# A change to a kernel

A Trainium2 kernel in Tile for eight cores. Each change is traced through the code before it is run; then its result is given, and at the end why.

## The inputs

From the reference program:

~~~python
kernel_name = 'mk_prb_d1_jaxref_r8_add70f'
~~~

The reference program's inputs, by name, type and shape, before any split over the cores:

~~~text
L0_attn_hidden_states: bfloat16 [4, 1024, 128]
L0_attn_W_q: bfloat16 [128, 128]
L0_attn_W_k: bfloat16 [128, 128]
L0_attn_W_v: bfloat16 [128, 128]
L0_attn_W_b: bfloat16 [128, 4]
L0_attn_conv_w_q: bfloat16 [128, 4]
L0_attn_conv_w_k: bfloat16 [128, 4]
L0_attn_conv_w_v: bfloat16 [128, 4]
L0_attn_fir_short_w: bfloat16 [4, 32, 3]
L0_attn_fir_long_w: bfloat16 [4, 32, 31]
L0_attn_W_fuse1: bfloat16 [512, 256]
L0_attn_b_fuse1: bfloat16 [256]
L0_attn_W_fuse2: bfloat16 [256, 16]
L0_attn_b_fuse2: bfloat16 [16]
L0_attn_others_log_tau: bfloat16 [4]
L0_attn_norm_w: bfloat16 [32]
L0_attn_W_o: bfloat16 [128, 128]
L0_ffn_Wgate: bfloat16 [128, 8]
L0_ffn_bgate: bfloat16 [8]
L0_ffn_W1: bfloat16 [8, 128, 256]
L0_ffn_b1: bfloat16 [8, 256]
L0_ffn_W2: bfloat16 [8, 128, 256]
L0_ffn_b2: bfloat16 [8, 256]
L0_ffn_Wg: bfloat16 [8, 256, 256]
L0_ffn_bg: bfloat16 [8, 256]
L0_ffn_Wl: bfloat16 [8, 256, 256]
L0_ffn_bl: bfloat16 [8, 256]
L0_ffn_W3: bfloat16 [8, 256, 128]
L0_ffn_b3: bfloat16 [8, 128]
~~~

## The kernel

This version passes the check below. Lines that stand in the diff are not repeated here, as marked.

~~~python
import numpy as np
import ml_dtypes
import concourse.bass as bass
import concourse.tile as tile
from concourse import mybir
from concourse.libnrt import PhysicalAddress
from concourse.replica_groups import get_dma_mask_from_physical, logical_to_physical_core_id
BF = mybir.dt.bfloat16
F32 = mybir.dt.float32
ALU = mybir.AluOpType
AF = mybir.ActivationFunctionType
AX = mybir.AxisListType
POOL = mybir.EngineType.Pool
X = "L0_attn_hidden_states"
LEVELS = (2, 4, 8, 16, 32, 64)
# ... lines 16 to 22 stand in the diff
    blocks = {}
    blocks["ident"] = (r == c) * 1.0
    low = (r == c + 1) & (c % 2 == 0)
    blocks["m2l"] = low * 1.0
    blocks["m2u"] = low.T * 1.0
    for b in LEVELS:
        same = (r // (2 * b)) == (c // (2 * b))
        blocks["mu%d" % b] = (same & ((r // b) % 2 == 0) & ((c // b) % 2 == 1)) * 1.0
    blocks["mA"] = (c >= r) * 1.0
    hb = (r // 32) == (c // 32)
    blocks["bo"] = hb * 1.0
    blocks["bo2"] = hb * 2.0
    blocks["bo32"] = hb / 32.0
    blocks["ones"] = np.ones((128, 128))
    blocks["zero"] = np.zeros((128, 128))
    names = list(blocks)
    arr = np.concatenate([blocks[n] for n in names], axis=1).astype(ml_dtypes.bfloat16)
    return names, np.ascontiguousarray(arr)
def _route(arm, rank):
    me = int(arm) % 128
    base = arm.logical - arm.logical % 8
    phys = logical_to_physical_core_id(base + rank, arm.node_id_4)
    pa = PhysicalAddress.from_phys(phys, node_id=arm.node_id_4)
    return dict(pid=pa.pnc, routing_id=pa.rid, dma_engine_mask=get_dma_mask_from_physical(me, phys))
def kernel(tc, ins, outs):
    nc = tc.nc
    V, S, G, PE, SP = nc.vector, nc.scalar, nc.gpsimd, nc.tensor, nc.sync
    I = {k[3:]: v for k, v in ins.items()}
    x = ins[X]
    out = outs[0]
# ... lines 53 to 59 stand in the diff
        cp = es.enter_context(tc.tile_pool(name="cp", bufs=1))
        wp = es.enter_context(tc.tile_pool(name="wp", bufs=2))
        psA = es.enter_context(tc.tile_pool(name="psA", bufs=4, space=bass.MemoryType.PSUM))
        psF = es.enter_context(tc.tile_pool(name="psF", bufs=3, space=bass.MemoryType.PSUM))
        psO = es.enter_context(tc.tile_pool(name="psO", bufs=1, space=bass.MemoryType.PSUM))
        dp = es.enter_context(tc.tile_pool(name="dp", bufs=1, space=bass.MemoryType.DRAM))
        def ct(name, shape, dt=BF):
# ... lines 67 to 97 stand in the diff
        SP.dma_start(out=wgate[:], in_=I["ffn_Wgate"][:, :])
        bgate = ct("bgate", [128, 8])
        SP.dma_start(out=bgate[:], in_=I["ffn_bgate"][:].partition_broadcast(128))
        fsw = ct("fsw", [128, 3])
# ... lines 102 to 111 stand in the diff
        Wl = ct("Wl", [128, 8, 2, 256])
        W3 = ct("W3", [128, 8, 2, 128])
        b3 = ct("b3", [8, 128])
        wf1 = ct("wf1", [128, 4, 256])
        wf2 = ct("wf2", [128, 2, 16])
        bf2 = ct("bf2", [128, 16])
# ... lines 118 to 183 stand in the diff
            V.tensor_mul(wf[:, i], wqkv[:, i, :].unsqueeze(1).to_broadcast([128, 4, 128]),
                         cw[:, i, :].rearrange("p (c j) -> p j c", j=4))
        kT = ct("kT", [128, N])
        qT = ct("qT", [128, N])
        vT = ct("vT", [128, 32 + N])
        for i, dst in ((1, kT[:]), (0, qT[:]), (2, vT[:, 32:])):
            p = pa()
            for j in range(4):
                PE.matmul(p[:], lhsT=wf[:, i, j], rhs=xnT[:, HALO - 3 + j:HALO - 3 + j + N], start=(j == 0), stop=(j == 3))
            S.activation(dst, p[:], AF.Silu)
        p = pa()
        for j in range(4):
            PE.matmul(p[:, 0:32], lhsT=wf[:, 2, j], rhs=xnT[:, HALO - 35 + j:HALO - 3 + j], start=(j == 0), stop=(j == 3))
        S.activation(vT[:, 0:32], p[:, 0:32], AF.Silu)
        wbr = ct("wbr", [128, 4, 32])
        V.tensor_copy(wbr[:], wb[:].unsqueeze(2).to_broadcast([128, 4, 32]))
        p = pa()
        PE.matmul(p[:], lhsT=wbr[:].rearrange("p h c -> p (h c)"), rhs=xo, start=True, stop=True)
        sb = ct("sb", [128, N])
        thb = ct("thb", [128, N], F32)
        S.activation(thb[:], p[:], AF.Tanh, scale=0.5)
        V.tensor_scalar(thb[:], thb[:], 1.0, 1e-18, ALU.add, ALU.max)
        S.activation(thb[:], thb[:], AF.Ln)
# ... lines 207 to 214 stand in the diff
        rk = ct("rk", [128, N])
        rq = ct("rq", [128, N])
        p = pa()
        PE.matmul(p[:], lhsT=C["bo2"], rhs=sqk[:], start=True, stop=True)
        tmp_rk = ct("tmp_rk", [128, N], F32)
        rsqrt(rk[:], p[:], 1, tmp_rk[:])
        V.tensor_mul(rk[:], rk[:], sb[:])
        V.tensor_mul(kp[:], kT[:], rk[:])
        p = pa()
# ... lines 224 to 233 stand in the diff
            return ap.unsqueeze(1).to_broadcast([128, 4, ap.shape[-1]])
        def halves(ap, b, which):
            return ap.rearrange("p t (n two b) -> p t n two b", two=2, b=b)[:, :, :, which, :]
# ... lines 237 to 242 stand in the diff
            for t in range(4):
# ... lines 244 to 256 stand in the diff
            for t in range(4):
                PE.transpose(p[:, t * 128:(t + 1) * 128], src[:, t * 128:(t + 1) * 128], ident)
# ... lines 259 to 317 stand in the diff
        for t in range(4):
            PE.matmul(p[:, t * 128:(t + 1) * 128], lhsT=Wn[:, t], rhs=Kt[:, t], start=True, stop=False)
            PE.matmul(p[:, t * 128:(t + 1) * 128], lhsT=ident, rhs=ident, start=False, stop=True)
        V.tensor_mul(Gt[:], p[:].rearrange("p (t j) -> p t j", t=4), bct(C["bo"]))
        p = pa()
        for t in range(4):
            PE.matmul(p[:, t * 128:(t + 1) * 128], lhsT=Kt[:, t], rhs=Ud[:, t], start=True, stop=True)
        V.tensor_mul(Nt[:], p[:].rearrange("p (t j) -> p t j", t=4), bct(C["bo"]))
        SPt = [None]
        xs = ct("SP1", [128, 256])
# ... lines 328 to 334 stand in the diff
            xs2 = ct("SP%d" % (t + 1), [128, 256])
            p = pa()
            PE.matmul(p[:, 0:w], lhsT=Gt[:, t], rhs=SPt[t][:, 0:w], start=True, stop=True)
            V.tensor_add(xs2[:, 0:128], p[:, 0:128], Nt[:, t])
            if t < 3:
                S.copy(xs2[:, 128:256], p[:, 128:256])
            SPt.append(xs2)
        Send = SPt[4][:, 0:128]
        for arm in tc.SwitchCoreId([POOL], n=128):
            rank = arm.logical % 8
            if rank % 2 == 0:
                r = _route(arm, rank + 1)
                ccm.remote_dma(recvS[:], Send, remote_sem=semS, **r)
            else:
                src = logical_to_physical_core_id(arm.logical - 1, arm.node_id_4)
                ne = bin(get_dma_mask_from_physical(src, int(arm) % 128)).count("1")
                ccm.wait_inc(semS, ne, acquire=[recvS[:]])
        qt = ct("qt", [128, N])
        p = pa()
        for t in range(4):
            for h in range(4):
# ... lines 356 to 362 stand in the diff
        S.copy(qp[:, 128:512], p[:, 128:512])
        pd = pa()
        PE.matmul(pd[:], lhsT=C["zero"], rhs=qn[:], start=True, stop=False, skip_group_check=True)
        for t in range(4):
            ts = slice(128 * t, 128 * t + 128)
            for h in range(4):
                PE.matmul(pd[32 * h:32 * h + 32, ts], lhsT=Ud[:, t, 32 * h:32 * h + 32], rhs=AT[:, h, t], start=False, stop=False, tile_position=(0, 32 * h), skip_group_check=True)
            if t:
                PE.matmul(pd[:, ts], lhsT=SPt[t][:, 0:128], rhs=qt[:, ts], start=False, stop=False, skip_group_check=True)
# ... lines 372 to 377 stand in the diff
            V.tensor_scalar(dg[:, j], ident, sc, None, ALU.mult)
        fl = ct("fl", [128, N])
        fs = ct("fs", [128, N])
        p = pf()
        for j in range(3):
            PE.matmul(p[:], lhsT=dg[:, 31 + j], rhs=vT[:, 32 - 2 + j:32 - 2 + j + N], start=(j == 0), stop=(j == 2))
        S.copy(fs[:], p[:])
        p = pf()
# ... lines 386 to 395 stand in the diff
            for k, r in enumerate((xo, fs[:], fl[:], dT[:])):
                PE.matmul(p[:], lhsT=wf1[:, k, f * 128:(f + 1) * 128], rhs=r, start=(k == 0), stop=(k == 3))
            S.activation(hid[:, f], p[:], AF.Gelu, bias=bT[:, 64 + f:65 + f])
        p = pa()
        for t in range(4):
            for f in range(2):
                PE.matmul(p[:, t * 16:(t + 1) * 16], lhsT=hid[:, f, t * 128:(t + 1) * 128], rhs=wf2[:, f], start=(f == 0), stop=(f == 1))
        lg = ct("lg", [128, 4, 4, 4], F32)
        V.tensor_add(lg[:].rearrange("p t h j -> p t (h j)"), p[:, 0:64].rearrange("p (t c) -> p t c", t=4), bct(bf2[:]))
        zt = ct("zt", [128, 16, 4], F32)
        lgv = lg[:].rearrange("p t h j -> p (t h) j")
        V.tensor_mul(zt[:, :, 0:3].rearrange("p (t h) j -> p t h j", t=4), lg[:, :, :, 0:3],
                     itau[:].unsqueeze(1).unsqueeze(3).to_broadcast([128, 4, 4, 3]))
        mx = ct("mx", [128, 16], F32)
        V.tensor_reduce(mx[:], zt[:, :, 0:3], axis=AX.X, op=ALU.max)
        V.tensor_tensor(zt[:, :, 0:3], zt[:, :, 0:3], mx[:].unsqueeze(2).to_broadcast([128, 16, 3]), ALU.subtract)
        V.tensor_copy(zt[:, :, 3:4], lgv[:, :, 3:4])
        th = ct("th", [128, 16, 4], F32)
        S.activation(th[:], zt[:], AF.Tanh, scale=0.5)
        den = ct("den", [128, 16, 3], F32)
        ex = ct("ex", [128, 16, 3], F32)
        V.tensor_scalar(den[:], th[:, :, 0:3], -1.0, 1.0, ALU.mult, ALU.add)
        V.reciprocal(den[:], den[:])
        V.scalar_tensor_tensor(ex[:], th[:, :, 0:3], 1.0, den[:], ALU.add, ALU.mult)
        sm = ct("sm", [128, 16], F32)
        V.tensor_reduce(sm[:], ex[:], axis=AX.X, op=ALU.add)
        pr = ct("pr", [128, 16], F32)
        V.tensor_scalar(pr[:], th[:, :, 3], 0.5, 0.5, ALU.mult, ALU.add)
        pv_ = ct("pv_", [128, 16], F32)
        V.tensor_scalar(pv_[:], pr[:], 0.09, 0.9, ALU.mult, ALU.add)
        V.tensor_mul(pv_[:], pv_[:], pr[:])
        wgt = ct("wgt", [128, 16], F32)
        V.tensor_scalar(wgt[:], pv_[:], -1.0, 1.0, ALU.mult, ALU.add)
        V.reciprocal(sm[:], sm[:])
        V.tensor_mul(wgt[:], wgt[:], sm[:])
        pp = ct("pp", [128, 16, 4])
        V.tensor_mul(pp[:, :, 0:3], ex[:], wgt[:].unsqueeze(2).to_broadcast([128, 16, 3]))
# ... lines 433 to 439 stand in the diff
            for t in range(4):
                PE.matmul(p[:, t * 128:(t + 1) * 128], lhsT=ppr[:, j, t].rearrange("p h c -> p (h c)"), rhs=ident, start=True, stop=True)
            V.tensor_mul(acc[:, j], src, p[:])
        o = ct("o", [128, N])
        V.tensor_add(acc[:, 0], acc[:, 0], acc[:, 1])
# ... lines 445 to 451 stand in the diff
        tmp_orn = ct("tmp_orn", [128, N], F32)
        rsqrt(orn[:], p[:], 0, tmp_orn[:])
        on = ct("on", [128, N])
        V.tensor_mul(on[:], o[:], orn[:])
        nwf = ct("nwf", [128, 1], F32)
# ... lines 457 to 538 stand in the diff
        for arm in tc.SwitchCoreId([POOL], n=128):
            rank = arm.logical % 8
            if rank:
                ccm.remote_dma(recv[:, rank, :], out_sb[:].rearrange("p t d -> p (t d)"), remote_sem=semO, **_route(arm, 0))
            else:
                tot = 0
                for r in range(1, 8):
                    src = logical_to_physical_core_id(arm.logical + r, arm.node_id_4)
                    tot += bin(get_dma_mask_from_physical(src, int(arm) % 128)).count("1")
                ccm.wait_inc(semO, tot, acquire=[recv[:]])
        of = out[:, :, :].rearrange("b s d -> (b s) d").rearrange("(r p t) d -> p r (t d)", r=8, t=4)
        SP.dma_start(out=of[:, 0, :], in_=out_sb[:].rearrange("p t d -> p (t d)"))
        SP.dma_start(out=of[:, 1:8, :], in_=recv[:, 1:8, :])
~~~

## The check

Each version is built for the chip and then run in the instruction-level simulator with its race detector on. The run must end, and the outputs must be finite and agree with the reference within bounds. A version can fail by a data race, a semaphore race, a deadlock, NaN or inf, wrong values, a read of memory that it has not written, or a refusal by the build. The simulator fills memory that was never written with NaN and refuses most reads of bytes that still belong to an earlier tile. Tile gives a tile its slot at its first write; tiles of one tag take their slots in the order in which the code first writes them, while other ready work may be reordered; a deadlock over slots is found when the kernel is built.

## Change 1, to the kernel above

~~~diff
--- before.py
+++ after.py
@@ -16,7 +16,7 @@
 HALO = 64
 N = 512
 def input_shard_spec():
-    return {X: (("core_a", "core_b"), None, None)}
+    return {X: (("core_a", "core_b"), "hbm", None)}
 def _consts():
     i = np.arange(128)
     r, c = i[:, None], i[None, :]
@@ -53,7 +53,6 @@
     names, arr = _consts()
     NCONST = arr.shape[1]
     cdram = nc.inline_tensor(arr, name="kconsts")
-    hdram = nc.inline_tensor(np.repeat(np.arange(2, dtype=np.float32)[:, None], 128, axis=1).reshape(256, 1), name="khalf")
     from contextlib import ExitStack
     es = ExitStack()
     with es:
@@ -67,31 +66,40 @@
             return cp.tile(shape, dt, name=name)
         def pa(dt=F32):
             return psA.tile([128, 512], dt, name="pa", tag="pa")
-        def pf():
-            return psF.tile([128, 512], F32, name="pf", tag="pf")
-        half = SP.partition_id() % 2
+        def py_():
+            return pa()[:, 0:256]
+        def pf(dt=F32):
+            return psF.tile([128, 512], dt, name="pf", tag="pf")
+        x_h = ct("x_h", [HALO, 128])
+        x_snd = ct("x_snd", [HALO, 128])
+        recvS = ct("recvS", [128, 128])
+        recv = ct("recv", [128, 8, 512])
+        out_sb = ct("out_sb", [128, 4, 128])
+        x_tm = ct("x_tm", [128, 4, 128])
+        SP.dma_start(out=x_tm[:], in_=x[0].rearrange("(p t) d -> p t d", t=4))
+        S.dma_start(out=x_snd[:], in_=x[0, 512 - HALO:512, :])
+        G.memset(x_h[:].bitcast(F32), 0.0)
+        G.memset(recvS[:].bitcast(F32), 0.0)
+        ccm = es.enter_context(tc.collective(replica_groups=[list(range(8))], shared_outs=[x_h[:], recvS[:], recv[:]], sems=3))
+        semH, semS, semO = ccm.sems
         epsb = ct("epsb", [128, 4], F32)
         for i, v in enumerate((1e-5, 2e-6, 1e-6, 0.0)):
             V.memset(epsb[:, i:i + 1], v)
+        S.preload_act_table_set("natural_log_exp_and_others")
         def rsqrt(dst, src, ei, tmp):
             n = src.shape[0]
             S.activation(tmp, src, AF.Ln, bias=epsb[0:n, ei:ei + 1])
-            S.activation(dst, tmp, AF.Exp, scale=-0.5)
-        x_tm = ct("x_tm", [128, 4, 128])
-        x_h = ct("x_h", [HALO, 128])
-        hmask = ct("hmask", [128, 1], F32)
-        SP.dma_start(out=x_tm[:], in_=x[0, bass.ds(half * 512, 512), :].rearrange("(p t) d -> p t d", t=4))
-        SP.dma_start(out=x_h[:], in_=x[0, 512 - HALO:512, :])
+            return S.activation(dst, tmp, AF.Exp, scale=-0.5)
         cb = ct("cb", [128, NCONST])
-        S.dma_start(out=cb[:], in_=cdram[:, :])
+        SP.dma_start(out=cb[:], in_=cdram[:, :])
         C = {n: cb[:, i * 128:(i + 1) * 128] for i, n in enumerate(names)}
-        SP.dma_start(out=hmask[:], in_=hdram[bass.ds(half * 128, 128), :])
         ident = C["ident"]
         wqkv = ct("wqkv", [128, 3, 128])
         cw = ct("cw", [128, 3, 512])
-        for i, (w, c) in enumerate((("attn_W_q", "attn_conv_w_q"), ("attn_W_k", "attn_conv_w_k"), ("attn_W_v", "attn_conv_w_v"))):
+        ld = ((0, "attn_W_q", "attn_conv_w_q"), (1, "attn_W_k", "attn_conv_w_k"), (2, "attn_W_v", "attn_conv_w_v"))
+        for i, w, c in (ld[1], ld[0], ld[2]):
             SP.dma_start(out=wqkv[:, i, :], in_=I[w][:, :])
-            S.dma_start(out=cw[:, i, :], in_=I[c][:, :].rearrange("c j -> (c j)").partition_broadcast(128))
+            G.dma_start(out=cw[:, i, :], in_=I[c][:, :].rearrange("c j -> (c j)").partition_broadcast(128))
         wb = ct("wb", [128, 4])
         SP.dma_start(out=wb[:], in_=I["attn_W_b"][:, :])
         wgate = ct("wgate", [128, 8])
@@ -102,10 +110,6 @@
         flw = ct("flw", [128, 31])
         SP.dma_start(out=fsw[:], in_=I["attn_fir_short_w"][:, :, :].rearrange("h c j -> (h c) j"))
         SP.dma_start(out=flw[:], in_=I["attn_fir_long_w"][:, :, :].rearrange("h c j -> (h c) j"))
-        brow = ct("brow", [66, 128])
-        for i, n in enumerate(("b1", "b2", "bg", "bl")):
-            SP.dma_start(out=brow[16 * i:16 * i + 16, :], in_=I["ffn_" + n][:, :].rearrange("e (k f) -> (e k) f", f=128))
-        SP.dma_start(out=brow[64:66, :], in_=I["attn_b_fuse1"][:].rearrange("(k f) -> k f", f=128))
         W1 = ct("W1", [128, 8, 256])
         W2 = ct("W2", [128, 8, 256])
         Wg = ct("Wg", [128, 8, 2, 256])
@@ -118,66 +122,62 @@
         ltau = ct("ltau", [128, 4])
         nw = ct("nw", [128, 1])
         wo = ct("wo", [128, 128])
+        brow = ct("brow", [66, 128])
         def load_ffn(lo, hi):
             SP.dma_start(out=W1[:, lo:hi], in_=I["ffn_W1"][lo:hi].rearrange("e h f -> h e f"))
             SP.dma_start(out=W2[:, lo:hi], in_=I["ffn_W2"][lo:hi].rearrange("e h f -> h e f"))
-            for e in range(lo, hi):
-                SP.dma_start(out=Wg[:, e], in_=I["ffn_Wg"][e].rearrange("(k h) f -> h k f", h=128))
-                SP.dma_start(out=Wl[:, e], in_=I["ffn_Wl"][e].rearrange("(k h) f -> h k f", h=128))
-                SP.dma_start(out=W3[:, e], in_=I["ffn_W3"][e].rearrange("(k h) f -> h k f", h=128))
-        load_ffn(0, 1)
-        SP.dma_start(out=b3[:], in_=I["ffn_b3"][:, :])
+            for Wt, n in ((Wg, "Wg"), (Wl, "Wl"), (W3, "W3")):
+                SP.dma_start(out=Wt[:, lo:hi].rearrange("h e k f -> h (e k) f"), in_=I["ffn_" + n][lo:hi].rearrange("e (k h) f -> h (e k) f", h=128))
+        for i, n in enumerate(("b1", "b2", "bg", "bl")):
+            SP.dma_start(out=brow[16 * i:16 * i + 16, :], in_=I["ffn_" + n][:, :].rearrange("e (k f) -> (e k) f", f=128))
+        SP.dma_start(out=brow[64:66, :], in_=I["attn_b_fuse1"][:].rearrange("(k f) -> k f", f=128))
+        SP.dma_start(out=ltau[:], in_=I["attn_others_log_tau"][:].partition_broadcast(128))
+        load_ffn(0, 2)
         SP.dma_start(out=wf1[:], in_=I["attn_W_fuse1"][:, :].rearrange("(k p) f -> p k f", p=128))
         SP.dma_start(out=wf2[:], in_=I["attn_W_fuse2"][:, :].rearrange("(k p) f -> p k f", p=128))
         SP.dma_start(out=bf2[:], in_=I["attn_b_fuse2"][:].partition_broadcast(128))
-        SP.dma_start(out=ltau[:], in_=I["attn_others_log_tau"][:].partition_broadcast(128))
+        load_ffn(2, 5)
         for h in range(4):
             SP.dma_start(out=nw[32 * h:32 * h + 32, :], in_=I["attn_norm_w"][:].rearrange("(c o) -> c o", o=1))
         SP.dma_start(out=wo[:], in_=I["attn_W_o"][:, :])
-        load_ffn(1, 4)
-        load_ffn(4, 8)
-        recvS = ct("recvS", [128, 128])
-        G.memset(recvS[:].bitcast(F32), 0.0)
-        recv = ct("recv", [128, 8, 512])
-        G.memset(recv[:].bitcast(F32), 0.0)
-        out_sb = ct("out_sb", [128, 4, 128])
-        ccm = es.enter_context(tc.collective(replica_groups=[list(range(8))], shared_outs=[recvS[:], recv[:]], sems=2))
-        semS, semO = ccm.sems
+        SP.dma_start(out=b3[:], in_=I["ffn_b3"][:, :])
+        load_ffn(5, 8)
+        for arm in tc.SwitchCoreId([POOL], n=128):
+            rank = arm.logical % 8
+            if rank % 2 == 0:
+                ccm.remote_dma(x_h[:], x_snd[:], remote_sem=semH, **_route(arm, rank + 1))
+            else:
+                src = logical_to_physical_core_id(arm.logical - 1, arm.node_id_4)
+                ne = bin(get_dma_mask_from_physical(src, int(arm) % 128)).count("1")
+                ccm.wait_inc(semH, ne, acquire=[x_h[:]])
         Uo = ct("Uo", [128, 6, 4, 4, 128])
         G.memset(Uo[:].bitcast(F32), 0.0)
         Yb = ct("Yb", [128, 5, 4, 4, 128])
         G.memset(Yb[:].bitcast(F32), 0.0)
-        itau = ct("itau", [128, 4], F32)
-        S.activation(itau[:], ltau[:], AF.Exp, scale=-1.0)
         st = ct("st", [128, 5, 6], F32)
         mv = ct("mv", [128, 5, 2], F32)
         rstd = ct("rstd", [128, 5], F32)
-        V.bn_stats(st[0:HALO, 4], x_h[:])
-        V.bn_aggr(mv[0:HALO, 4], st[0:HALO, 4])
         for t in range(4):
             V.bn_stats(st[:, t], x_tm[:, t, :])
             V.bn_aggr(mv[:, t], st[:, t])
         lnv = ct("lnv", [128, 5], F32)
         rsqrt(rstd[:, 0:4], mv[:, 0:4, 1], 0, lnv[:, 0:4])
+        xn = ct("xn", [128, 5, 128])
+        for t in range(4):
+            V.tensor_scalar(xn[:, t], x_tm[:, t, :], mv[:, t, 0:1], rstd[:, t:t + 1], ALU.subtract, ALU.mult)
+        V.bn_stats(st[0:HALO, 4], x_h[:])
+        V.bn_aggr(mv[0:HALO, 4], st[0:HALO, 4])
         rsqrt(rstd[0:HALO, 4:5], mv[0:HALO, 4:5, 1], 0, lnv[0:HALO, 4:5])
-        V.tensor_mul(rstd[0:HALO, 4:5], rstd[0:HALO, 4:5], hmask[0:HALO, :])
-        xn = ct("xn", [128, 5, 128])
         V.tensor_scalar(xn[0:HALO, 4], x_h[:], mv[0:HALO, 4, 0:1], rstd[0:HALO, 4:5], ALU.subtract, ALU.mult)
-        for t in range(4):
-            V.tensor_scalar(xn[:, t], x_tm[:, t, :], mv[:, t, 0:1], rstd[:, t:t + 1], ALU.subtract, ALU.mult)
         xnT = ct("xnT", [128, HALO + N])
         xT = ct("xT", [128, N])
+        pn = pa(BF)
+        for t in range(4):
+            PE.transpose(pn[:, t * 128:(t + 1) * 128], xn[:, t], ident)
+        V.tensor_copy(xnT[:, HALO:].rearrange("d (p t) -> d t p", t=4), pn[:].rearrange("d (t p) -> d t p", t=4))
         ph = pa(BF)
         PE.transpose(ph[:, 0:HALO], xn[0:HALO, 4], ident[0:HALO, 0:HALO])
         V.tensor_copy(xnT[:, 0:HALO], ph[:, 0:HALO])
-        pn = pa(BF)
-        for t in range(4):
-            PE.transpose(pn[:, t * 128:(t + 1) * 128], xn[:, t], ident)
-        V.tensor_copy(xnT[:, HALO:].rearrange("d (p t) -> d t p", t=4), pn[:].rearrange("d (t p) -> d t p", t=4))
-        px = pa(BF)
-        for t in range(4):
-            PE.transpose(px[:, t * 128:(t + 1) * 128], x_tm[:, t], ident)
-        S.copy(xT[:].rearrange("d (p t) -> d t p", t=4), px[:].rearrange("d (t p) -> d t p", t=4))
         xo = xnT[:, HALO:]
         wf = ct("wf", [128, 3, 4, 128])
         for i in (1, 0, 2):
@@ -207,8 +207,8 @@
         S.activation(sb[:], thb[:], AF.Exp, scale=0.5)
         sqk = ct("sqk", [128, N])
         sqq = ct("sqq", [128, N])
-        G.tensor_mul(sqk[:], kT[:], kT[:])
-        G.tensor_mul(sqq[:], qT[:], qT[:])
+        V.tensor_mul(sqk[:], kT[:], kT[:])
+        V.tensor_mul(sqq[:], qT[:], qT[:])
         kp = ct("kp", [128, N])
         qn = ct("qn", [128, N])
         vp = ct("vp", [128, N])
@@ -224,10 +224,17 @@
         PE.matmul(p[:], lhsT=C["bo"], rhs=sqq[:], start=True, stop=True)
         tmp_rq = ct("tmp_rq", [128, N], F32)
         rsqrt(rq[:], p[:], 2, tmp_rq[:])
+        itau = ct("itau", [128, 4], F32)
+        last_exp = S.activation(itau[:], ltau[:], AF.Exp, scale=-1.0)
         V.tensor_mul(qn[:], qT[:], rq[:])
         V.tensor_mul(vp[:], vT[:, 32:], sb[:])
-        T = ct("T", [128, 4, 4, 128])
-        TT = ct("TT", [128, 4, 4, 128])
+        TTT = ct("TTT", [128, 4, 1152])
+        def Tv(h, w):
+            return TTT[:, h, 512 * w:512 * w + 512].rearrange("p (t j) -> p t j", t=4)
+        def upd(h, b):
+            q = 512 + b
+            v = TTT[:, h, 0:2 * q].rearrange("p (w q) -> p w q", w=2)[:, :, 0:512]
+            return v.rearrange("p w (n two b) -> p w n two b", two=2, b=b)[:, :, :, 0, :]
         nM = ct("nM", [128, 4, 4, 128])
         AT = ct("AT", [128, 4, 4, 128])
         def bct(ap):
@@ -237,6 +244,8 @@
         def mask_half(ap, b, which):
             m = ap.rearrange("p (n two b) -> p n two b", two=2, b=b)[:, :, which, :]
             return m.unsqueeze(1).to_broadcast([128, 4, 128 // (2 * b), b])
+        i2 = names.index("m2l")
+        m2lu = cb[:, i2 * 128:(i2 + 2) * 128]
         for h in range(4):
             hs = slice(32 * h, 32 * h + 32)
             p = pa()
@@ -244,13 +253,17 @@
                 ts = slice(128 * t, 128 * t + 128)
                 PE.matmul(p[:, ts], lhsT=kp[hs, ts], rhs=kp[hs, ts], start=True, stop=True)
             S.activation(nM[:, h].rearrange("p t j -> p (t j)"), p[:], AF.Copy, scale=-1.0)
-            G.tensor_mul(T[:, h], nM[:, h], bct(C["m2l"]))
-            G.tensor_add(T[:, h], T[:, h], bct(ident))
-            G.tensor_mul(TT[:, h], nM[:, h], bct(C["m2u"]))
-            G.tensor_add(TT[:, h], TT[:, h], bct(ident))
-            for li, b in enumerate(LEVELS):
-                eng = V if li < 2 else G
-                eng.tensor_mul(halves(Uo[:, li, h], b, 1), halves(nM[:, h], b, 1), mask_half(C["mu%d" % b], b, 1))
+            V.tensor_mul(TTT[:, h, 0:1024].rearrange("p (w t j) -> p w t j", w=2, t=4),
+                         nM[:, h].unsqueeze(1).to_broadcast([128, 2, 4, 128]),
+                         m2lu.rearrange("p (w j) -> p w j", w=2).unsqueeze(2).to_broadcast([128, 2, 4, 128]))
+            V.tensor_add(TTT[:, h, 0:1024].rearrange("p (n j) -> p n j", n=8), TTT[:, h, 0:1024].rearrange("p (n j) -> p n j", n=8),
+                         ident.unsqueeze(1).to_broadcast([128, 8, 128]))
+            for li, b in enumerate(LEVELS[:3]):
+                V.tensor_mul(halves(Uo[:, li, h], b, 1), halves(nM[:, h], b, 1), mask_half(C["mu%d" % b], b, 1))
+        for li, b in enumerate(LEVELS):
+            if li >= 3:
+                for h in range(4):
+                    G.tensor_mul(halves(Uo[:, li, h], b, 1), halves(nM[:, h], b, 1), mask_half(C["mu%d" % b], b, 1))
         B = ct("B", [128, 4, 4, 64])
         for src, o in ((kp, 32), (vp, 0)):
             p = pa(BF)
@@ -259,59 +272,57 @@
             S.copy(B[:, :, :, o:o + 32], p[:].rearrange("p (t h d) -> p t h d", t=4, h=4))
         Kt = ct("Kt", [128, 4, 128])
         G.tensor_copy(Kt[:].rearrange("p t (h d) -> p t h d", h=4), B[:, :, :, 32:64])
+        def two(ap, b, which):
+            return ap.rearrange("p (n two b) -> p n two b", two=2, b=b)[:, :, which, :]
         for li, b in enumerate(LEVELS[:5]):
             last = b == 32
             for h in range(4):
-                py = pa()
-                yv = py[:, 0:256].rearrange("p (t n b) -> p t n b", t=4, b=b)
+                py = py_()
+                yv = py[:].rearrange("p (t n b) -> p t n b", t=4, b=b)
                 for t in range(4):
-                    PE.matmul(yv[:, t], lhsT=Uo[:, li, h, t], rhs=T[:, h, t].rearrange("p (n two b) -> p n two b", two=2, b=b)[:, :, 0, :], start=True, stop=True)
+                    PE.matmul(yv[:, t], lhsT=Uo[:, li, h, t], rhs=two(Tv(h, 0)[:, t], b, 0), start=True, stop=True)
                 Y = Yb[:, li, h]
                 S.copy(halves(Y, b, 0), yv)
-                if not last:
-                    px_ = pa()
-                    xv = px_[:, 0:256].rearrange("p (t n b) -> p t n b", t=4, b=b)
-                    for t in range(4):
-                        PE.matmul(xv[:, t], lhsT=TT[:, h, t], rhs=Y[:, t].rearrange("p (n two b) -> p n two b", two=2, b=b)[:, :, 0, :], start=True, stop=True)
                 pz = pa()
-                zv = pz[:, 0:256].rearrange("p (t n b) -> p t n b", t=4, b=b)
+                pv = pz[:].rearrange("p (w t n b) -> p w t n b", w=2, t=4, b=b)
                 for t in range(4):
-                    PE.matmul(zv[:, t], lhsT=Y[:, t], rhs=TT[:, h, t].rearrange("p (n two b) -> p n two b", two=2, b=b)[:, :, 1, :], start=True, stop=True)
-                if not last:
-                    V.tensor_add(halves(T[:, h], b, 0), halves(T[:, h], b, 0), xv)
-                V.tensor_add(halves(TT[:, h], b, 1), halves(TT[:, h], b, 1), zv)
-        for h in range(4):
-            hs = slice(32 * h, 32 * h + 32)
-            p = pa()
-            for t in range(4):
-                ts = slice(128 * t, 128 * t + 128)
-                PE.matmul(p[:, ts], lhsT=kp[hs, ts], rhs=qn[hs, ts], start=True, stop=True)
-            V.tensor_mul(AT[:, h], p[:].rearrange("p (t j) -> p t j", t=4), bct(C["mA"]))
+                    if not last:
+                        PE.matmul(pv[:, 0, t], lhsT=Tv(h, 1)[:, t], rhs=two(Y[:, t], b, 0), start=True, stop=True)
+                    PE.matmul(pv[:, 1, t], lhsT=Y[:, t], rhs=two(Tv(h, 1)[:, t], b, 1), start=True, stop=True)
+                if last:
+                    V.tensor_add(halves(Tv(h, 1), b, 1), halves(Tv(h, 1), b, 1), pv[:, 1])
+                else:
+                    u = upd(h, b)
+                    V.tensor_add(u, u, pz[:].rearrange("p (w n b) -> p w n b", w=2, b=b))
         Ysb = ct("Ysb", [128, 4, 4, 64])
         R = ct("R", [128, 4, 4, 64])
         Ud = ct("Ud", [128, 4, 128])
         Wn = ct("Wn", [128, 4, 128])
-        for tp in range(2):
-            t0 = 2 * tp
-            py = pa()
-            pv = py[:].rearrange("p (t h d) -> p t h d", t=2, h=4)
-            for t in range(2):
-                for h in range(4):
-                    PE.matmul(pv[:, t, h], lhsT=TT[:, h, t0 + t], rhs=B[:, t0 + t, h], start=True, stop=True)
-            S.copy(Ysb[:, t0:t0 + 2], pv)
+        for h in range(4):
+            hs = slice(32 * h, 32 * h + 32)
+            py = py_()
+            pv = py[:].rearrange("p (t d) -> p t d", t=4)
+            for t in range(4):
+                PE.matmul(pv[:, t], lhsT=Tv(h, 1)[:, t], rhs=B[:, t, h], start=True, stop=True)
+            S.copy(Ysb[:, h], pv)
             pz = pa()
-            zv = pz[:].rearrange("p (t h d) -> p t h d", t=2, h=4)
-            for t in range(2):
-                for h in range(4):
-                    PE.matmul(zv[:, t, h], lhsT=Uo[:, 5, h, t0 + t], rhs=Ysb[:, t0 + t, h], start=True, stop=True)
-            V.tensor_add(R[:, t0:t0 + 2], B[:, t0:t0 + 2], zv)
+            zv = pz[:, 0:256].rearrange("p (t d) -> p t d", t=4)
+            for t in range(4):
+                PE.matmul(zv[:, t], lhsT=Uo[:, 5, h, t], rhs=Ysb[:, h, t], start=True, stop=True)
+            V.tensor_add(R[:, h], B[:, :, h], zv)
             pu = pa()
-            uv = pu[:].rearrange("p (t h d) -> p t h d", t=2, h=4)
-            for t in range(2):
-                for h in range(4):
-                    PE.matmul(uv[:, t, h], lhsT=TT[:, h, t0 + t], rhs=R[:, t0 + t, h], start=True, stop=True)
-            V.tensor_copy(Ud[:, t0:t0 + 2].rearrange("p t (h d) -> p t h d", h=4), uv[:, :, :, 0:32])
-            S.activation(Wn[:, t0:t0 + 2].rearrange("p t (h d) -> p t h d", h=4), uv[:, :, :, 32:64], AF.Copy, scale=-1.0)
+            uv = pu[:, 0:256].rearrange("p (t d) -> p t d", t=4)
+            for t in range(4):
+                PE.matmul(uv[:, t], lhsT=Tv(h, 1)[:, t], rhs=R[:, h, t], start=True, stop=True)
+            V.tensor_copy(Ud[:, :, hs], uv[:, :, 0:32])
+            S.activation(Wn[:, :, hs], uv[:, :, 32:64], AF.Copy, scale=-1.0)
+        for h in range(4):
+            hs = slice(32 * h, 32 * h + 32)
+            p = pa()
+            for t in range(4):
+                ts = slice(128 * t, 128 * t + 128)
+                PE.matmul(p[:, ts], lhsT=kp[hs, ts], rhs=qn[hs, ts], start=True, stop=True)
+            V.tensor_mul(AT[:, h], p[:].rearrange("p (t j) -> p t j", t=4), bct(C["mA"]))
         Gt = ct("Gt", [128, 4, 128])
         Nt = ct("Nt", [128, 4, 128])
         p = pa()
@@ -328,7 +339,7 @@
         p = pa()
         PE.matmul(p[:, 0:128], lhsT=Gt[:, 0], rhs=ident, start=True, stop=True)
         S.copy(xs[:, 128:256], p[:, 0:128])
-        G.tensor_copy(xs[:, 0:128], Nt[:, 0])
+        V.tensor_copy(xs[:, 0:128], Nt[:, 0])
         SPt.append(xs)
         for t in range(1, 4):
             w = 256 if t < 3 else 128
@@ -356,7 +367,7 @@
                 PE.matmul(p[32 * h:32 * h + 32, t * 128:(t + 1) * 128], lhsT=Wn[:, t, 32 * h:32 * h + 32], rhs=AT[:, h, t], start=True, stop=True, tile_position=(0, 32 * h))
         V.tensor_add(qt[:], qn[:], p[:])
         qp = ct("qp", [128, N])
-        G.tensor_copy(qp[:, 0:128], qt[:, 0:128])
+        V.tensor_copy(qp[:, 0:128], qt[:, 0:128])
         p = pa()
         for t in range(1, 4):
             PE.matmul(p[:, t * 128:(t + 1) * 128], lhsT=SPt[t][:, 128:256], rhs=qt[:, t * 128:(t + 1) * 128], start=True, stop=True)
@@ -372,6 +383,59 @@
         PE.matmul(pd[:], lhsT=recvS[:], rhs=qp[:], start=False, stop=True, skip_group_check=True)
         dT = ct("dT", [128, N])
         S.activation(dT[:], pd[:], AF.Copy, scale=float(2.0 ** -0.5))
+        bT = ct("bT", [128, 66], F32)
+        p = pf(BF)
+        PE.transpose(p[:, 0:66], brow[:], ident[0:66, 0:66])
+        V.tensor_copy(bT[:], p[:, 0:66])
+        po = psO.tile([128, 512], F32, name="po", tag="po")
+        PE.matmul(po[:], lhsT=C["zero"], rhs=xo, start=True, stop=False, skip_group_check=True)
+        def tok(ap, t):
+            return ap.rearrange("c (p t) -> c t p", t=4)[:, t, :]
+        px = pf(BF)
+        for t in range(4):
+            PE.transpose(px[:, t * 128:(t + 1) * 128], x_tm[:, t], ident)
+        S.copy(xT[:].rearrange("d (p t) -> d t p", t=4), px[:].rearrange("d (t p) -> d t p", t=4))
+        p = pf()
+        for t in range(4):
+            PE.matmul(p[:, t * 8:(t + 1) * 8], lhsT=tok(xT[:], t), rhs=wgate[:], start=True, stop=True)
+        p2 = pf()
+        PE.matmul(p2[:, 0:8], lhsT=C["ones"], rhs=wgate[:], start=True, stop=True)
+        csg = ct("csg", [128, 8], F32)
+        V.tensor_copy(csg[:], p2[:, 0:8])
+        bgf = ct("bgf", [128, 8], F32)
+        V.tensor_copy(bgf[:], bgate[:])
+        gt = ct("gt", [128, 4, 8], F32)
+        V.tensor_mul(gt[:], csg[:].unsqueeze(1).to_broadcast([128, 4, 8]), mv[:, 0:4, 0:1].to_broadcast([128, 4, 8]))
+        V.tensor_tensor(gt[:], p[:, 0:32].rearrange("p (t e) -> p t e", t=4), gt[:], ALU.subtract)
+        V.tensor_mul(gt[:], gt[:], rstd[:, 0:4].unsqueeze(2).to_broadcast([128, 4, 8]))
+        V.tensor_add(gt[:], gt[:], bgf[:].unsqueeze(1).to_broadcast([128, 4, 8]))
+        m8 = ct("m8", [128, 4, 8], F32)
+        for t in range(4):
+            V.max(m8[:, t], gt[:, t])
+        dd = ct("dd", [128, 4], F32)
+        V.tensor_tensor(dd[:], m8[:, :, 0], m8[:, :, 1], ALU.subtract)
+        S.activation(dd[:], dd[:], AF.Tanh, scale=0.5)
+        w2 = ct("w2", [128, 4], F32)
+        V.tensor_scalar(w2[:], dd[:], -0.5, 0.5, ALU.mult, ALU.add)
+        g1 = ct("g1", [128, 4, 8], F32)
+        g2 = ct("g2", [128, 4, 8], F32)
+        V.tensor_tensor(g1[:], gt[:], m8[:, :, 0:1].to_broadcast([128, 4, 8]), ALU.is_ge)
+        V.tensor_tensor(g2[:], gt[:], m8[:, :, 1:2].to_broadcast([128, 4, 8]), ALU.is_ge)
+        V.tensor_mul(g1[:], g1[:], dd[:].unsqueeze(2).to_broadcast([128, 4, 8]))
+        V.tensor_mul(g2[:], g2[:], w2[:].unsqueeze(2).to_broadcast([128, 4, 8]))
+        comb = ct("comb", [128, 4, 8])
+        V.tensor_add(comb[:], g1[:], g2[:])
+        combT = ct("combT", [8, N])
+        p = pf(BF)
+        for t in range(4):
+            PE.transpose(p[0:8, t * 128:(t + 1) * 128], comb[:, t], ident)
+        V.tensor_copy(combT[:].rearrange("e (p t) -> e t p", t=4), p[0:8, :].rearrange("e (t p) -> e t p", t=4))
+        cdr = dp.tile([8, N], BF, name="cdr")
+        SP.dma_start(out=cdr[:, :], in_=combT[:])
+        cbc = ct("cbc", [128, 8, N])
+        SP.dma_start(out=cbc[:], in_=cdr[:, :].partition_broadcast(128))
+        for t in range(4):
+            PE.matmul(po[:, t * 128:(t + 1) * 128], lhsT=tok(combT[:], t), rhs=b3[:], start=False, stop=False, skip_group_check=True)
         dg = ct("dg", [128, 34, 128])
         for j in range(34):
             sc = flw[:, j:j + 1] if j < 31 else fsw[:, j - 31:j - 30]
@@ -386,10 +450,6 @@
         for j in range(31):
             PE.matmul(p[:], lhsT=dg[:, j], rhs=vT[:, 2 + j:2 + j + N], start=(j == 0), stop=(j == 30))
         S.copy(fl[:], p[:])
-        bT = ct("bT", [128, 66], F32)
-        p = pa(BF)
-        PE.transpose(p[:, 0:66], brow[:], ident[0:66, 0:66])
-        V.tensor_copy(bT[:], p[:, 0:66])
         hid = ct("hid", [128, 2, N])
         for f in range(2):
             p = pa()
@@ -433,7 +493,7 @@
         V.tensor_copy(pp[:, :, 3], pv_[:])
         ppr = ct("ppr", [128, 4, 4, 4, 32])
         for j in range(4):
-            G.tensor_copy(ppr[:, j].rearrange("p t h c -> p (t h) c"), pp[:, :, j].unsqueeze(2).to_broadcast([128, 16, 32]))
+            V.tensor_copy(ppr[:, j].rearrange("p t h c -> p (t h) c"), pp[:, :, j].unsqueeze(2).to_broadcast([128, 16, 32]))
         acc = ct("acc", [128, 4, N])
         for j, src in enumerate((fs[:], fl[:], dT[:], vT[:, 32:])):
             p = pa()
@@ -445,7 +505,7 @@
         V.tensor_add(acc[:, 2], acc[:, 2], acc[:, 3])
         V.tensor_add(o[:], acc[:, 0], acc[:, 2])
         osq = ct("osq", [128, N])
-        G.tensor_mul(osq[:], o[:], o[:])
+        V.tensor_mul(osq[:], o[:], o[:])
         p = pa()
         PE.matmul(p[:], lhsT=C["bo32"], rhs=osq[:], start=True, stop=True)
         orn = ct("orn", [128, N])
@@ -457,82 +517,38 @@
         V.tensor_copy(nwf[:], nw[:])
         won = ct("won", [128, 128])
         V.tensor_scalar(won[:], wo[:], nwf[:], None, ALU.mult)
-        po = psO.tile([128, 512], F32, name="po", tag="po")
-        PE.matmul(po[:], lhsT=C["zero"], rhs=xo, start=True, stop=False, skip_group_check=True)
-        def tok(ap, t):
-            return ap.rearrange("c (p t) -> c t p", t=4)[:, t, :]
-        p = pa()
-        for t in range(4):
-            PE.matmul(p[:, t * 8:(t + 1) * 8], lhsT=tok(xT[:], t), rhs=wgate[:], start=True, stop=True)
-        p2 = pa()
-        PE.matmul(p2[:, 0:8], lhsT=C["ones"], rhs=wgate[:], start=True, stop=True)
-        csg = ct("csg", [128, 8], F32)
-        V.tensor_copy(csg[:], p2[:, 0:8])
-        bgf = ct("bgf", [128, 8], F32)
-        V.tensor_copy(bgf[:], bgate[:])
-        gt = ct("gt", [128, 4, 8], F32)
-        V.tensor_mul(gt[:], csg[:].unsqueeze(1).to_broadcast([128, 4, 8]), mv[:, 0:4, 0:1].to_broadcast([128, 4, 8]))
-        V.tensor_tensor(gt[:], p[:, 0:32].rearrange("p (t e) -> p t e", t=4), gt[:], ALU.subtract)
-        V.tensor_mul(gt[:], gt[:], rstd[:, 0:4].unsqueeze(2).to_broadcast([128, 4, 8]))
-        V.tensor_add(gt[:], gt[:], bgf[:].unsqueeze(1).to_broadcast([128, 4, 8]))
-        m8 = ct("m8", [128, 4, 8], F32)
-        for t in range(4):
-            V.max(m8[:, t], gt[:, t])
-        dd = ct("dd", [128, 4], F32)
-        V.tensor_tensor(dd[:], m8[:, :, 0], m8[:, :, 1], ALU.subtract)
-        S.activation(dd[:], dd[:], AF.Tanh, scale=0.5)
-        w2 = ct("w2", [128, 4], F32)
-        V.tensor_scalar(w2[:], dd[:], -0.5, 0.5, ALU.mult, ALU.add)
-        g1 = ct("g1", [128, 4, 8], F32)
-        g2 = ct("g2", [128, 4, 8], F32)
-        V.tensor_tensor(g1[:], gt[:], m8[:, :, 0:1].to_broadcast([128, 4, 8]), ALU.is_ge)
-        V.tensor_tensor(g2[:], gt[:], m8[:, :, 1:2].to_broadcast([128, 4, 8]), ALU.is_ge)
-        V.tensor_mul(g1[:], g1[:], dd[:].unsqueeze(2).to_broadcast([128, 4, 8]))
-        V.tensor_mul(g2[:], g2[:], w2[:].unsqueeze(2).to_broadcast([128, 4, 8]))
-        comb = ct("comb", [128, 4, 8])
-        V.tensor_add(comb[:], g1[:], g2[:])
-        combT = ct("combT", [8, N])
-        p = pa(BF)
-        for t in range(4):
-            PE.transpose(p[0:8, t * 128:(t + 1) * 128], comb[:, t], ident)
-        V.tensor_copy(combT[:].rearrange("e (p t) -> e t p", t=4), p[0:8, :].rearrange("e (t p) -> e t p", t=4))
-        cdr = dp.tile([8, N], BF, name="cdr")
-        S.dma_start(out=cdr[:, :], in_=combT[:])
-        cbc = ct("cbc", [128, 8, N])
-        S.dma_start(out=cbc[:], in_=cdr[:, :].partition_broadcast(128))
-        for t in range(4):
-            PE.matmul(po[:, t * 128:(t + 1) * 128], lhsT=tok(combT[:], t), rhs=b3[:], start=False, stop=False, skip_group_check=True)
         def bias(i, e, f):
             c = 16 * i + 2 * e + f
             return bT[:, c:c + 1]
-        for e in range(8):
-            z = wp.tile([128, 2, N], BF, name="z")
-            oo = wp.tile([128, 2, N], BF, name="oo")
-            for f in range(2):
-                fsl = slice(f * 128, (f + 1) * 128)
-                p1 = pf()
-                PE.matmul(p1[:], lhsT=W1[:, e, fsl], rhs=xo, start=True, stop=True)
-                x1 = wp.tile([128, N], BF, name="x1")
-                S.activation(x1[:], p1[:], AF.Identity, bias=bias(0, e, f))
-                p2 = pf()
-                PE.matmul(p2[:], lhsT=W2[:, e, fsl], rhs=xo, start=True, stop=True)
-                V.scalar_tensor_tensor(z[:, f], p2[:], bias(1, e, f), x1[:], ALU.add, ALU.mult)
-            for f in range(2):
-                fsl = slice(f * 128, (f + 1) * 128)
-                p1 = pf()
-                for k in range(2):
-                    PE.matmul(p1[:], lhsT=Wg[:, e, k, fsl], rhs=z[:, k], start=(k == 0), stop=(k == 1))
-                sg = wp.tile([128, N], BF, name="sg")
-                S.activation(sg[:], p1[:], AF.Silu, bias=bias(2, e, f))
-                sc = wp.tile([128, N], BF, name="sc")
-                G.tensor_mul(sc[:], sg[:], cbc[:, e])
-                p2 = pf()
-                for k in range(2):
-                    PE.matmul(p2[:], lhsT=Wl[:, e, k, fsl], rhs=z[:, k], start=(k == 0), stop=(k == 1))
-                V.scalar_tensor_tensor(oo[:, f], p2[:], bias(3, e, f), sc[:], ALU.add, ALU.mult)
-            for t in range(4):
+        with tc.issue_after(last_exp.ins):
+            for e in range(8):
+                z = wp.tile([128, 2, N], BF, name="z")
+                oo = wp.tile([128, 2, N], BF, name="oo")
                 for f in range(2):
-                    PE.matmul(po[:, t * 128:(t + 1) * 128], lhsT=tok(oo[:, f], t), rhs=W3[:, e, f], start=False, stop=False, skip_group_check=True)
+                    fsl = slice(f * 128, (f + 1) * 128)
+                    p1 = pf()
+                    PE.matmul(p1[:], lhsT=W1[:, e, fsl], rhs=xo, start=True, stop=True)
+                    x1 = wp.tile([128, N], BF, name="x1")
+                    S.activation(x1[:], p1[:], AF.Identity, bias=bias(0, e, f))
+                    p2 = pf()
+                    PE.matmul(p2[:], lhsT=W2[:, e, fsl], rhs=xo, start=True, stop=True)
+                    V.scalar_tensor_tensor(z[:, f], p2[:], bias(1, e, f), x1[:], ALU.add, ALU.mult)
+                for f in range(2):
+                    fsl = slice(f * 128, (f + 1) * 128)
+                    p1 = pf()
+                    for k in range(2):
+                        PE.matmul(p1[:], lhsT=Wg[:, e, k, fsl], rhs=z[:, k], start=(k == 0), stop=(k == 1))
+                    sg = wp.tile([128, N], BF, name="sg")
+                    S.activation(sg[:], p1[:], AF.Silu, bias=bias(2, e, f))
+                    sc = wp.tile([128, N], BF, name="sc")
+                    G.tensor_mul(sc[:], sg[:], cbc[:, e])
+                    p2 = pf()
+                    for k in range(2):
+                        PE.matmul(p2[:], lhsT=Wl[:, e, k, fsl], rhs=z[:, k], start=(k == 0), stop=(k == 1))
+                    V.scalar_tensor_tensor(oo[:, f], p2[:], bias(3, e, f), sc[:], ALU.add, ALU.mult)
+                for t in range(4):
+                    for f in range(2):
+                        PE.matmul(po[:, t * 128:(t + 1) * 128], lhsT=tok(oo[:, f], t), rhs=W3[:, e, f], start=False, stop=False, skip_group_check=True)
         for t in range(4):
             PE.matmul(po[:, t * 128:(t + 1) * 128], lhsT=tok(on[:], t), rhs=won[:], start=False, stop=(t == 3), skip_group_check=True)
         V.tensor_add(out_sb[:].rearrange("p t d -> p (t d)"), x_tm[:].rearrange("p t d -> p (t d)"), po[:])
~~~

### Trace

1. The diff, hunk by hunk.
- `input_shard_spec`: the sequence axis of `x` is now sharded over "hbm"; `khalf`, `half` and `hmask` go.
- Prologue: `py_`, `pf(dt)` and `x_snd` are new. `x_h`, `recvS`, `recv`, `out_sb` and `x_tm` move up. The memset of `recv` goes, and `x_h` becomes a shared output with `semH`.
- Loads: `cw` moves to Pool, `cb` to SP, and `load_ffn` issues one DMA per weight.
- A new Pool switch sends the halo. The order of norms and transposes changes.
- `T` and `TT` merge into `TTT`. `Uo` masks split by level. `upd` merges two updates; the last solve goes per head.
- Several Pool ops move to Vector. The gate block, `bT` and `px`, using `pf`, and `po` move up.
- The expert loop sits inside `tc.issue_after(last_exp.ins)`.

2. Sharding. The old read was `half * 512`, length 512; the new one is `x[0]`, 512 rows if "hbm" halves 1024. The even rank holds the first half. Its `x_snd` is local rows 448..511, the rows that `x_h` loaded before. Whether "hbm" pairs with logical rank parity is not printed in the diff, but the old `partition_id() % 2` and `rank % 2` already had to agree.

3. Halo on both parities. Does an even rank get the old masked value? `G.memset(x_h[:].bitcast(F32), 0.0)` gives mean 0 and variance 0. `rsqrt` uses bias 1e-5, so rstd is about 316 and (0 - 0) * 316 = 0. Formerly rstd was multiplied by zero, giving the same result. Odd ranks acquire `x_h` through `ccm.wait_inc(semH, ne, acquire=[x_h[:]])`, traced before `V.bn_stats(st[0:HALO, 4], x_h[:])`.

4. Can the peer's halo land before the memset? The memset is traced before `tc.collective(... shared_outs=[x_h[:], ...])`, and peers wait for a collective's ready signals. `recvS` uses the same form. `semH`, `semS` and `semO` each have one use, so no increment of one meets another's wait. Rank 0's arm sends and has no `wait_inc` on `semH`; rank 1's has one. No core-to-core cycle forms: 0→1, 2→3, 4→5, 6→7.

5. `recv`. Who writes it now? Rank 0 receives slots 1..7 from ranks 1..7, and the acquire precedes the final DMA. Slot 0 is never read. Ranks 1..7 have no local writer of `recv`, yet `SP.dma_start(out=of[:, 1:8, :], in_=recv[:, 1:8, :])` runs on every core, so those ranks copy NaN into their own `out`. Does this reach a checked result? The old version left zeros in seven eighths of those outputs and put the own shard in slot 0, which cannot match the reference on ranks 1..7. Value comparison therefore rests on rank 0. Whether finiteness is tested on the other ranks' buffers, or on a DMA in passing, is not printed. The suspicion stays open. The bytes belong to no earlier tile, since `cp` has one buffer per name.

6. Weight DMAs. `Wg` is [128, 8, 2, 256]: e step 512, k step 256, so (e k) merges. On the DRAM side k steps 128 rows and e 256 rows, which also merges. `W3` has steps 256 and 128. The ranges 0..2, 2..5, 5..8 cover all eight experts. `brow` fills rows 0..63 and 64..65.

7. `TTT` build. `names` begins ident, m2l, m2u, so `m2lu` is blocks 1 and 2. Output [128, 2, 4, 128] takes nM broadcast over w and masks broadcast over t. w = 0 is T, w = 1 is TT. The identity is added to eight blocks. Three free dims already occur in `halves` operands.

8. `upd`. b = 2: q = 514, v takes 0..511 and 514..1025; half 0 of w = 1 starts at 514, 518, ..., last 1022..1023. That is half 1 of TT. b = 8: starts 520, 536, ..., last 1016..1023. b = 16: starts 528, last 1008..1023. The slice ends at 1056, below 1152. Does the view touch unwritten bytes 1024 and up? The retained half ends at 1023, so it does not.

9. Level loop. `pz` holds w = 0 in columns 0..255 and w = 1 in 256..511, 2 KiB, one bank. Each matmul is start and stop on its own 64 columns, so clearing the bank's bits harms no accumulation, as the Trainium skill's PSUM page says for groups that do not accumulate. Both products are read from TT and `Y` before `V.tensor_add(u, u, ...)`. For b = 32, w = 0 is neither written nor read; only `pv[:, 1]` is added.

10. Final solve. For h = 0..3, `py` is four 64-column products with `rhs=B[:, t, h]`. `Ysb[:, h]` and `R[:, h]` are [128, 4, 64] against `B[:, :, h]`. `Ud[:, :, hs]` gets 32 columns per t. The same equations as the old per-t pairs. `py_()` yields a view, then `py[:]` re-slices it whole; the shape stays [128, 256].

11. `Uo` split. Levels 0..2 come from Vector, 3..5 from Pool, all after the Pool memset by tile dependencies. Level 5 is read in the solve as before. No PSUM operand reaches Pool.

12. PSUM. 4 + 3 + 1 banks remain. In the gate, `p` and `p2` are two live `pf` tiles out of three; `px` and the `bT` tile are released by their copies. `po` is alone in its bank and its zero matmul precedes the `b3` terms. Could FFN tiles hold slots that `last_exp` needs? `last_exp` reads only `ltau`, which an early SP DMA writes, so Scalar's FFN work waits on nothing behind it. FIR tiles take `pf` slots ahead of experts and need only `vT` and `dg`. No cycle.

13. DRAM bounce. `cdr` is written and then read from SP; Tile orders the two through the tile's dependency.

14. Space. TTT is 9216 bytes against 8192, plus 256 for `x_snd`, less 4 for `hmask`. Growth is about 1.3 KiB, and the large visible tiles leave room.

15. Weighing. The index, shape and slot checks closed. The riskiest new access is the final read of unwritten `recv` on ranks 1..7. For rank 0 it is closed by `ccm.wait_inc(semO, tot, acquire=[recv[:]])`; for the rest it is harmless only if their outputs are unchecked, which the old zeros suggest. The forecast is a pass, with NaN as the main alternative.

Verdict before the run: it passes the check (chance of passing: 62 in 100).

### Result

The version read memory that it had not written, or went out of bounds.

~~~text
concourse.bass_interp.WorkerFailure: Worker process crashed during simulation: 2 (exit code 1), 3 (exit code 1), 4 (exit code 1), 5 (exit code 1), 6 (exit code 1), 7 (exit code 1), 8 (exit code 1)
Worker 2 raised RuntimeError: Attempt to read data for sbuf tensor recv_114 (id: 9) accessed memory that's uninitialized
(The other workers' errors are in this exception's `raised`, and on stderr.)
~~~

## Trying a fix

Step 5 found this fault and left it open: change 1 dropped the zero fill of `recv`. The message names `recv_114` in worker 2, and workers 2 to 8 failed, likely ranks 1..7. The fill must return before `tc.collective`, ahead of any peer's write.

~~~diff
--- before.py
+++ after.py
@@ -81,4 +81,5 @@
         G.memset(x_h[:].bitcast(F32), 0.0)
         G.memset(recvS[:].bitcast(F32), 0.0)
+        G.memset(recv[:].bitcast(F32), 0.0)
         ccm = es.enter_context(tc.collective(replica_groups=[list(range(8))], shared_outs=[x_h[:], recvS[:], recv[:]], sems=3))
         semH, semS, semO = ccm.sems
~~~

Every rank now has a local write of all of `recv` before the final DMA reads slots 1..7, and rank 0 still acquires its peers' data. The fill precedes the collective, as those of `x_h` and `recvS` do, so it cannot meet a remote write. It adds no space or count. The final read may have failed early on seven workers, so a wrong value or a race elsewhere could still have been hidden. Chance of passing: 86 in 100.

The patched version passed the check.

The run confirms that filling all of `recv` before the collective removes the refused read, and that no other failure was hidden behind it in this check; the patched version was not run on a chip. The patch cures the fault but gives up the change's removal of that fill. It makes the bytes that ranks 1 to 7 copy defined zeros; it does not make their outputs the full result. Slot 0 is never read, so a fill of slots 1 to 7 would likely do; no run tested that.

## Why change 1 failed

The check's own text decides: a version can fail by a read of memory that it has not written, and this `dma_start` from never-written bytes of `recv` does, whatever the output is used for. Before the change, the local fill gave every core defined bytes, though only rank 0 receives into `recv`. On a chip the failing version's copy would carry leftover SBUF bytes into the outputs of ranks 1 to 7, never the full result, with no hang; only the checker objects, as far as the code shows (not run).

The trace in hindsight. Step 5 found the exact read, then asked whether those outputs are compared or tested for finiteness. That was the wrong question, since the read itself fails. The step's remark that the bytes belong to no earlier tile closed only the other half of the rule. Its statement that those ranks copy NaN into `out` is false for this check as well: the simulator refused the read. Step 15 repeated the error by calling the read harmless if outputs are unchecked, and named NaN as the alternative instead of the refused read.

Step 1 is wrong that `px` moves up: the diff moves it down, from before `xo` to after `dT`. Step 8's "bytes 1024 and up" are elements of a bf16 row, not bytes; its ranges hold as element counts. The patched version puts back the fill whose loss step 5 noted.

To carry over. When a change removes a memset from a buffer that remote sends fill, list for each rank who writes the bytes that this rank reads, code outside the rank switch included. A `dma_start` that reads SBUF bytes with no writer on some rank fails this check by itself, whether or not that rank's output is compared.
